# A change to a kernel

A Trainium2 kernel in raw Bass. Each change is traced through the code before it is run; then its result is given, and at the end why.

## The inputs

The reference program's inputs, by name, type and shape:

~~~text
x: float32 [32, 128, 128]
ctx_1024: float32 [32, 77, 128]
L0_attn_Wq: float32 [1024, 128]
L0_attn_Wk: float32 [1024, 128]
L0_attn_Wv: float32 [1024, 128]
L0_attn_Wg: float32 [8, 128]
L0_attn_bg: float32 [8]
L0_attn_Wdl: float32 [96, 128]
L0_attn_Lparam: float32 [8, 12]
L0_attn_Wo: float32 [128, 1024]
L0_attn_ln_g: float32 [128]
L0_attn_ln_b: float32 [128]
L0_xattn_Wq: float32 [128, 128]
L0_xattn_bq: float32 [128]
L0_xattn_Wk: float32 [128, 128]
L0_xattn_bk: float32 [128]
L0_xattn_Wv: float32 [128, 128]
L0_xattn_bv: float32 [128]
L0_xattn_Wo: float32 [128, 128]
L0_xattn_bo: float32 [128]
L0_ffn_norm_weight: float32 [128]
L0_ffn_gate_w: float32 [8, 128]
L0_ffn_w1: float32 [8, 256, 128]
L0_ffn_b1: float32 [8, 256]
L0_ffn_w2: float32 [8, 128, 256]
L0_ffn_b2: float32 [8, 128]
L1_attn_Wqkv: float32 [384, 128]
L1_attn_Wout: float32 [128, 128]
L1_attn_Wpos: float32 [16, 4]
L1_attn_coeffs: float32 [4, 101]
L1_xattn_ln_gamma: float32 [128]
L1_xattn_ln_beta: float32 [128]
L1_xattn_w_q: float32 [128, 1024]
L1_xattn_w_kv: float32 [128, 2048]
L1_xattn_w_out: float32 [1024, 128]
L1_xattn_b_out: float32 [128]
L1_xattn_gate: float32 [1]
L1_ffn_router_w: float32 [16, 128]
L1_ffn_gate_up_proj: float32 [16, 128, 256]
L1_ffn_down_proj: float32 [16, 128, 128]
L1_ffn_shared_gate_w: float32 [512, 128]
L1_ffn_shared_up_w: float32 [512, 128]
L1_ffn_shared_down_w: float32 [128, 512]
~~~

## The kernel

This version passes the check below. Parts that the changes do not touch are left out, as marked.

~~~python
from collections import namedtuple
from contextlib import ExitStack
import numpy as np
import concourse.bass as bass
from concourse import mybir
F32 = mybir.dt.float32
BF16 = mybir.dt.bfloat16
U32 = mybir.dt.uint32
I32 = mybir.dt.int32
ALU = mybir.AluOpType
ACT = mybir.ActivationFunctionType
AX = mybir.AxisListType
P = 128
BATCH = 32
T = 128
D = 128
M = 77
G = 4
# ... lines 19 to 34 left out
        self.engine, self.semaphore, self.i, self.per_group, self.links = engine, semaphore, i, per_group, 0
# ... lines 36 to 44 left out
class Core:
# ... lines 46 to 57 left out
        self.bank = ctx.enter_context(nc.psum_tensor("bank", [P, 8, 512], F32))
    def sbuf(self, name, shape, dtype=F32):
        return self.ctx.enter_context(self.nc.sbuf_tensor(name, shape, dtype))
# ... lines 61 to 63 left out
    def semaphore(self, name):
# ... lines 65 to 78 left out
    def __init__(self, core, sbuf, name, eps=LN_EPS):
        self.core, self.nc, self.eps = core, core.nc, eps
# ... lines 81 to 110 left out
class Norm(Moments):
# ... lines 112 to 129 left out
    def xnT_by_scalar(self, act, i, bank):
        act.wait_ge(self.flipped, at(i, 1, 1))
        self.nc.scalar.copy(self.xnT[:, :], bank[:, :]).then_inc(self.xnT_ready, 1)
class Weights:
    def __init__(self, core):
        self.core, self.loads, self.landed, self.count = core, [], {}, {}
    def load(self, stage, name, shape, source, dtype=F32):
        if stage not in self.landed:
            self.landed[stage] = self.core.ctx.enter_context(self.core.nc.semaphore(f"{stage}_weights_landed"))
            self.count[stage] = 0
        tile = self.core.sbuf(name, shape, dtype)
        self.loads.append((stage, tile, source))
        self.count[stage] += 16
        return tile
    def start_loads(self, sp, wanted):
        for stage, tile, source in self.loads:
            if wanted(stage):
                sp.dma_start(tile[tuple(slice(None) for _ in tile.shape)], source).then_inc(self.landed[stage], 16)
H1 = 8
LEVELS = 8
TB = P // LEVELS
NB = T // TB
# ... lines 152 to 157 stand in the diff
def units_of(b):
    return (3 * (b // 2),) if b % 2 == 0 else (3 * (b // 2) + 1, 3 * (b // 2) + 2)
def early_of(b):
    return 3 * (b // 2) + 1
def late_of(b):
    return 3 * (b // 2) + 2 * (b % 2)
def is_early(u):
    return u % 3 == 1
def batch_of(u):
    return u // 3 * 2 + (1 if u % 3 else 0)
def level_constants():
    band = np.zeros((LEVELS, TB, 2 * T - TB), np.float32)
    for b in range(TB):
        for c in range(2 * T - TB):
            distance = b - (c - (T - TB))
            if 0 <= distance < T:
                band[0 if distance == 0 else int(np.log2(distance)) + 1, b, c] = 1.0
    u, t = np.arange(T)[:, None], np.arange(T)[None, :]
    upto = (u <= t).astype(np.float32)
# ... lines 177 to 191 stand in the diff
    w.s1_wk = w.load("s1_fold", "w_s1_k", [P, H1, D], a["s1_wk"].rearrange(heads, s=P))
    w.s1_wv = w.load("s1_fold", "w_s1_v", [P, H1, D], a["s1_wv"].rearrange(heads, s=P))
    w.s1_woT = w.load("s1_fold", "w_s1_oT", [P, H1, D], a["s1_woT"].rearrange(heads, s=P))
    w.s1_small = w.load("s1_first", "w_s1_small", [P, SMALL], a["s1_small"])
    w.s1_bias = w.load("s1_first", "w_s1_bias", [P, SMALL], a["s1_bias"].unsqueeze(0).to_broadcast([P, SMALL]))
    w.s1_g = w.load("s1", "w_s1_g", [P, D], a["s1_g"].unsqueeze(0).to_broadcast([P, D]))
    w.s1_b = w.load("s1", "w_s1_b", [P, D], a["s1_b"].unsqueeze(0).to_broadcast([P, D]))
# ... lines 199 to 206 stand in the diff
            return local.enter_context(nc.sbuf_tensor(name, shape, dtype))
        stats2 = sbuf("s1_stats2", [P, G, 6])
# ... lines 209 to 222 left out
        qT = sbuf("s1_qT", [P, 3, NB, H1, TB])
        v = sbuf("s1_v", [P, 3, H1 * D])
# ... lines 225 to 237 stand in the diff
        sem = core.plain_semaphore
# ... lines 239 to 245 stand in the diff
        fold_kept = sem("s1_fold_kept")
        stats_ready = sem("s1_stats_ready")
# ... lines 248 to 255 left out
        log_ready = sem("s1_log_ready")
        rates_ready = sem("s1_rates_ready")
# ... lines 258 to 264 stand in the diff
        weight_ready = sem("s1_weight_ready")
        score_done = sem("s1_score_done")
# ... lines 267 to 277 left out
        filled = sem("s1_filled")
        drained = sem("s1_drained")
        bank = core.bank
        LEVEL, SCORE, OUT = 2, 4, 6
        waits.update(x_of=lambda engine, g: engine.wait_ge(x_ready, g + 1),
                     memory=lambda engine: engine.wait_ge(out_done, BATCH),
                     score_banks=lambda pe: pe.wait_ge(aT_ready, UNITS1),
                     work_bank=lambda pe: pe.wait_ge(y_ready, BATCH))
# ... lines 286 to 291 left out
        place = {}
        def take(*user):
# ... lines 294 to 301 stand in the diff
        NORM, SCALE, TURN, SMALLS, MAGNITUDE, SOFT, OPERANDS = -8, -7, -6, -5, -4, -3, -2
        for step in range(FIRST, LAST):
            if 0 <= step < BATCH:
                for u in units_of(step):
                    take("decay", u)
            if 0 <= step + 1 < BATCH:
                for part in ("q", "v"):
                    take(part, step + 1, 0)
                    take(part, step + 1, 1)
            if group_at(step, TURN) is not None:
                take("xnT", group_at(step, TURN))
            if group_at(step, SMALLS) is not None:
                take("small", group_at(step, SMALLS))
            if group_at(step, SOFT) is not None:
                take("sums", group_at(step, SOFT))
# ... lines 317 to 324 left out
        def _(sp):
            def load_x(g):
                if g >= 2:
# ... lines 328 to 337 stand in the diff
                    sp.wait_ge(lam_landed, g * 16 * LEVELS)
                sp.dma_start(scratch[:, :, :], soft[:, :, :, :].rearrange("p l n h -> p l (n h)")).then_inc(spilled, 16)
# ... lines 340 to 342 left out
                for l in range(LEVELS):
                    sp.dma_start(lam[l * TB:(l + 1) * TB, g % 2, :, :, :].rearrange("b a n h -> b a (n h)"),
                                 scratch[:, l, :].rearrange("(a b) c -> b a c", b=TB)).then_inc(lam_landed, 16)
# ... lines 346 to 352 left out
            load_x(0)
            w.start_loads(sp, lambda stage: stage == "s1_first")
# ... lines 355 to 362 stand in the diff
            w.start_loads(sp, lambda stage: stage == "bias")
            rearrange_levels(1)
# ... lines 365 to 378 left out
        def _(pool):
# ... lines 380 to 388 left out
            def level_of(b):
                g, n = b // G, b % G
                pool.wait_ge(lam_landed, (g + 1) * 16 * LEVELS)
                if b >= 2:
                    pool.wait_ge(level_done, max(early_of(b - 2), late_of(b - 2)) + 1)
                nc.gpsimd.tensor_tensor(
                    level[:, b % 2, :, :, :],
# ... lines 396 to 429 stand in the diff
                                        ALU.add).then_inc(variance2_ready, 1)
                pool.wait_ge(variance2_ready, g + 1)
# ... lines 432 to 450 left out
            nc.gpsimd.memset(aT[:, :, :, 0:TH], 0.0).then_inc(corner_cleared, 1)
            for step in range(FIRST, LAST):
                if group_at(step, NORM) is not None:
# ... lines 454 to 461 stand in the diff
                    add_to_x(group_at(step, G + 2))
                if step == BATCH - 4:
# ... lines 464 to 467 left out
        def _(act):
# ... lines 469 to 476 left out
            def decay_of(u):
                act.wait_ge(filled, place["decay", u] + 1)
# ... lines 479 to 482 left out
            def exp_of(u):
                act.wait_ge(drained, place["decay", u] + 1)
                nc.scalar.activation(decay[:, u % 2, :], decay[:, u % 2, :], ACT.Exp, scale=-1.0).then_inc(decay_ready, 1)
            def keep_q(b, c):
                act.wait_ge(filled, place["q", b, c] + 1)
                if b >= 3:
                    act.wait_ge(score_done, max(early_of(b - 3), late_of(b - 3)) + 1)
                nc.scalar.copy(qT[:, b % 3, :, c * (H1 // 2):(c + 1) * (H1 // 2), :].rearrange("p a h b -> p h a b"),
                               bank[:, ring_bank("q", b, c), :].rearrange("p (h a b) -> p h a b", a=NB,
                                                                          b=TB)).then_inc(drained, 1)
            def keep_v(b, c):
# ... lines 494 to 496 left out
                nc.scalar.copy(v[:, b % 3, c * 512:(c + 1) * 512],
                               bank[:, ring_bank("v", b, c), :]).then_inc(drained, 1)
            def keep_xnT(g):
                act.wait_ge(filled, place["xnT", g] + 1)
                if g >= 3:
                    act.wait_ge(score_done, late_of(G * (g - 2) - 1) + 1)
                nc.scalar.copy(xnT[:, g % 3, :], bank[:, ring_bank("xnT", g), :]).then_inc(drained, 1)
            def keep_small(g):
# ... lines 505 to 507 left out
                nc.scalar.copy(raw[:, :, :, :].rearrange("p n l h -> p (n l h)"),
                               bank[:, ring_bank("small", g), 0:G * SMALL]).then_inc(drained, 1)
            def logs_of(g):
                act.wait_ge(magnitude_ready, g + 1)
                nc.scalar.activation(log[:, :, :, :], log[:, :, :, :], ACT.Exp).then_inc(exp_ready, 1)
                act.wait_ge(exp_ready, g + 1)
                nc.scalar.activation(log[:, :, :, :], log[:, :, :, :], ACT.Ln, bias=1.0).then_inc(log_ready, 1)
# ... lines 515 to 522 stand in the diff
                nc.scalar.copy(filtered, bank[0:FILTERS, ring_bank("filtered", 0), 0:SPAN]).then_inc(drained, 1)
            def keep_by_head():
                act.wait_ge(filled, place["by_head", 0] + 1)
                nc.scalar.copy(by_head, bank[0:H, ring_bank("by_head", 0), 0:SPAN]).then_inc(drained, 1)
            def keep_bias(k):
                act.wait_ge(filled, place["bias", k] + 1)
                nc.scalar.copy(w.bias[:, 4 * k:4 * k + 4, :].rearrange("p h t -> p (h t)"),
                               bank[:, ring_bank("bias", k), :]).then_inc(drained, 1)
# ... lines 531 to 566 left out
        def _(dve):
# ... lines 568 to 592 left out
            def magnitude_of(g):
                dve.wait_ge(drained, place["small", g] + 1)
                if g == 0:
                    dve.wait_ge(w.landed["s1_first"], w.count["s1_first"])
                nc.vector.tensor_tensor(
                    pre[:, :, :, :].rearrange("p l n h -> p n l h"), raw[:, :, :, :],
# ... lines 599 to 601 left out
                nc.vector.scalar_tensor_tensor(log[:, :, :, :], pre[:, :, :, :], -1.0, pre[:, :, :, :], ALU.mult,
                                               ALU.min).then_inc(magnitude_ready, 1)
            def soft_of(g):
                dve.wait_ge(log_ready, g + 1)
# ... lines 606 to 618 stand in the diff
                if u >= 2:
                    dve.wait_ge(aT_ready, u - 1)
                nc.vector.tensor_tensor(weight[:, u % 2, :], decay[:, u % 2, :], bank[:, LEVEL + u % 2, :],
                                        ALU.mult).then_inc(weight_ready, 1)
            def product(b, u, into, rows, t):
                return nc.vector.tensor_tensor(
                    aT[into, b % 2, :, t].rearrange("p h (a b) -> p a h b", b=TB),
                    bank[rows, SCORE + u % 2, :].rearrange("p (a h b) -> p a h b", h=H1, b=TB),
                    weight[rows, u % 2, :].rearrange("p (a h b) -> p a h b", h=H1, b=TB), ALU.mult)
            def aT_of(u):
# ... lines 629 to 633 left out
                if is_early(u):
# ... lines 635 to 637 left out
                    product(b, u, slice(0, TH), slice(TH, T), slice(0, TH)).then_inc(aT_ready, 1)
                else:
                    product(b, u, slice(0, P), slice(0, P), slice(TH, T)).then_inc(aT_ready, 1)
# ... lines 641 to 666 left out
            for step in range(FIRST, LAST):
                if group_at(step, G + 2) is not None:
# ... lines 669 to 674 left out
                if group_at(step, G + 1) is not None:
                    moments2_of(group_at(step, G + 1))
                if group_at(step, NORM) is not None:
# ... lines 678 to 683 stand in the diff
                    soft_of(group_at(step, SOFT))
                if step == SOFT:
                    for h in range(H1):
# ... lines 687 to 693 left out
        def _(pe):
# ... lines 695 to 714 left out
            def small_of(g):
                into = fill("small", g)
                if g == 0:
                    pe.wait_ge(w.landed["s1_first"], w.count["s1_first"])
# ... lines 719 to 721 left out
                                            xnT[:, g % 3, n * T:(n + 1) * T], w.s1_small[:, :], start=True, stop=True)
                last.then_inc(filled, 1)
# ... lines 724 to 730 stand in the diff
                for k in range(H1 // 2):
                    last = nc.tensor.matmul(bank[:, into, k * T:(k + 1) * T], qk[:, c * (H1 // 2) + k, :],
                                            xnT[:, b // G % 3, b % G * T:(b % G + 1) * T], start=True, stop=True)
                last.then_inc(filled, 1)
            def value_of(b, c):
                into = fill("v", b, c)
                nc.tensor.matmul(bank[:, into, :], xnT[:, b // G % 3, b % G * T:(b % G + 1) * T],
                                 vo[:, c * (H1 // 2):(c + 1) * (H1 // 2), :].rearrange("p h d -> p (h d)"),
# ... lines 739 to 753 stand in the diff
            def level_part(b, u, a, rows, **position):
                start = T - TB - TB * a
                c = a % (NB // 2)
                return nc.tensor.matmul(
                    bank[rows, LEVEL + u % 2, c * H1 * TB:(c + 1) * H1 * TB],
                    w.band[:, start:start + rows.stop - rows.start],
                    level[:, b % 2, a, :, :].rearrange("p h b -> p (h b)"), start=True, stop=True, **position)
            def level_of(u):
# ... lines 762 to 765 left out
                if is_early(u):
                    for a in range(NB // 2):
# ... lines 768 to 790 left out
            def out_of(b):
                pe.wait_ge(aT_ready, max(early_of(b), late_of(b)) + 1)
# ... lines 793 to 799 left out
            def filters():
                into = fill("filtered", 0)
                pe.wait_ge(w.landed["bias"], w.count["bias"])
# ... lines 803 to 809 left out
            def flip_bias(k):
                into = fill("bias", k)
                pe.wait_ge(bias_landed, 32)
                half, first = k // 2, 4 * (k % 2)
# ... lines 814 to 816 left out
            for step in range(FIRST, LAST):
# ... lines 818 to 839 left out
                if step == SOFT:
                    pe.wait_ge(w.landed["s1_fold"], w.count["s1_fold"])
# ... lines 842 to 856 left out
H = 16
HU = 8
U = G * H // HU
QUADS = 2 * U
SCORE, FLIP, WORK = 0, 4, 6
NORM_FLIP = U - 2
class Softmax:
    def __init__(self, core, sbuf, name, keys, bias=None, shares=False):
        self.core, self.nc, self.keys, self.bias, self.shares = core, core.nc, keys, bias, shares
# ... lines 866 to 882 left out
    def lower_by_vector(self, dve, i, u):
# ... lines 884 to 887 left out
        first = SCORE + 2 * (u % 2)
# ... lines 889 to 941 left out
DH = D // H
LANES = 4
LANE = P // LANES
STEP = LANE + DH
def narrow_constants():
    row = np.arange(P)[:, None] % LANE // DH
# ... lines 948 to 959 left out
def narrow_attention(nc, core, w, s, t, before, stack, ctxT_dram=None, bias=None):
    cross = ctxT_dram is not None
    first = 0 if cross else DENSE_FIRST
    keys = M if cross else T
    scale = float(DH) ** -0.5
    def sbuf(name, shape, dtype=F32):
        return stack.enter_context(nc.sbuf_tensor(s + name, shape, dtype))
# ... lines 967 to 983 left out
    def x_at(b, count=1):
# ... lines 985 to 990 left out
    sem = core.plain_semaphore
# ... lines 992 to 1005 left out
    filled = sem(s + "_filled")
    drained = sem(s + "_drained")
# ... lines 1008 to 1018 left out
    bank = core.bank
    FLIPS, SCORE, WORK = (7, 0, 1), 2, 6
    A, B, OUT = 0, T, slice(2 * T, 2 * T + D)
    scores_read = lowered if cross else biased
    place = {}
    def take(*user):
        place[user] = len(place)
# ... lines 1026 to 1029 left out
    for step in range(BATCH + 1):
# ... lines 1031 to 1033 left out
        for part in range(2):
# ... lines 1035 to 1058 left out
    def by_gpsimd(pool, piece, following=None):
# ... lines 1060 to 1081 left out
        def lower(b):
            for u in range(2):
                pool.wait_ge(peak_ready, 2 * b + u + 1)
                part = p[:, b % 2, HU * u:HU * (u + 1), :]
# ... lines 1086 to 1093 left out
        if piece == "norm":
            pool.wait_ge(w.landed[s], w.count[s])
# ... lines 1096 to 1136 left out
    def by_scalar(act, piece, following=None):
# ... lines 1138 to 1145 left out
        def keep_xnT(g):
            act.wait_ge(filled, place["xn", g] + 1)
            nc.scalar.copy(xnT[:, :], bank[:, flip_bank("xn", g), :]).then_inc(drained, 1)
        def keep_k(g):
# ... lines 1150 to 1155 left out
            else:
                nc.scalar.copy(out, into).then_inc(drained, 1)
# ... lines 1158 to 1177 left out
        def exp_of(b, u):
            part = p[:, b % 2, HU * u:HU * (u + 1), :]
            act.wait_ge(lowered, 2 * b + u + 1)
            nc.scalar.activation(part, part, ACT.Exp).then_inc(exp_ready, 1)
# ... lines 1182 to 1190 left out
        def keep_bias():
            act.wait_ge(filled, place["bias", 0] + 1)
            nc.scalar.copy(bo[:, :], bank[:, flip_bank("bias", 0), 0:D]).then_inc(drained, 1)
# ... lines 1194 to 1196 left out
        if piece == "keys":
            act.wait_ge(w.landed[s], w.count[s])
# ... lines 1199 to 1210 left out
        for step in range(BATCH + 1):
# ... lines 1212 to 1239 left out
    def by_vector(dve, piece, following=None):
# ... lines 1241 to 1259 left out
        def peak_of(b, u):
            if cross:
                part = scores_at(u).rearrange("p g (j m) -> p g j m", m=keys)
                out = peak[:, b % 2, HU * u:HU * (u + 1)].rearrange("p (g j) -> p g j", j=LANES)
            else:
                dve.wait_ge(biased, 2 * b + u + 1)
                part, out = p[:, b % 2, HU * u:HU * (u + 1), :], peak[:, b % 2, HU * u:HU * (u + 1)]
                if b >= 2:
                    dve.wait_ge(lowered, 2 * (b - 2) + u + 1)
            nc.vector.tensor_reduce(out, part, AX.X, ALU.max).then_inc(peak_ready, 1)
# ... lines 1270 to 1298 left out
        if piece == "norm":
            moments_of(0)
            if cross:
                dve.wait_ge(w.landed[s], w.count[s])
# ... lines 1303 to 1311 left out
        for step in range(BATCH + 3):
# ... lines 1313 to 1336 left out
    def by_tensor(pe, piece, following=None):
# ... lines 1338 to 1382 left out
        def flip_p(b, part):
            pe.wait_ge(exp_ready, 2 * b + part + 1)
# ... lines 1385 to 1390 left out
        def weigh(b):
# ... lines 1392 to 1397 left out
            for at_column, of_lane in ((A, lambda r, j: v[0:keys, b % G, r, LANE * j:LANE * (j + 1)]),
                                       (B, lambda r, j: ones[0:keys, LANE * j:LANE * (j + 1)])):
                for j in range(LANES):
                    for r in range(LANES):
                        last = nc.tensor.matmul(
                            bank[LANE * r:LANE * (r + 1), WORK, at_column:at_column + T], of_lane(r, j),
                            pT[0:keys, b % 2, LANES * r + j, :], start=(j == 0), stop=(j == LANES - 1),
                            tile_position=(0, LANE * r))
# ... lines 1406 to 1412 left out
        if piece == "keys":
            pe.wait_ge(w.landed[s], w.count[s])
# ... lines 1415 to 1430 left out
        for step in range(BATCH + 3):
# ... lines 1432 to 1461 left out
    def main(following=None):
        nonlocal p, peak, pT, v, ones, inverse, oT
        with ExitStack() as local:
            def late(name, shape):
                return local.enter_context(nc.sbuf_tensor(s + name, shape, F32))
# ... lines 1467 to 1493 left out
    after = After(x_of=lambda engine, g: engine.wait_ge(x_ready, G * (g + 1)),
                  memory=lambda engine: engine.wait_ge(x_ready, BATCH), score_banks=None, work_bank=None,
                  gather=None, turns=Turns(place, filled, drained, flip_bank, wait_turn))
# ... lines 1497 to 1512 left out
SORTED = GROUPS - DENSE
# ... lines 1514 to 1524 left out
DENSE_FIRST = GROUPS - DENSE
# ... lines 1526 to 1546 left out
def stage3(nc, core, w, a, sorted_dram, done_dram, regions_cleared, before, stack):
    def sbuf(name, shape, dtype=F32):
        return stack.enter_context(nc.sbuf_tensor("s3_" + name, shape, dtype))
# ... lines 1550 to 1565 left out
    where = sbuf("where", [P, G, 8], U32)
# ... lines 1567 to 1573 left out
    chosen = sbuf("chosen", [P, SORTED * G, E3], BF16)
    sums = sbuf("sums", [P, E3])
    running = sbuf("running", [P, SORTED + 1, E3], BF16)
    earlier = sbuf("earlier", [P, P], BF16)
# ... lines 1578 to 1586 left out
    rows = tokens[:, 0:FLIGHTS, :, :].rearrange("p f n d -> p (f n) d")
# ... lines 1588 to 1590 left out
    def sem(name):
        return core.ctx.enter_context(nc.semaphore("s3_" + name))
# ... lines 1593 to 1600 left out
    filled = sem("filled")
    drained = sem("drained")
# ... lines 1603 to 1627 left out
    bank = core.bank
# ... lines 1629 to 1663 left out
    def drained_of(name, g):
        return before.turns.drained if in_front(name, g) else drained
# ... lines 1666 to 1691 left out
    def clear_rows(sp, region, k, done):
        count = (region.stop - region.start) // CLEARINGS3
# ... lines 1694 to 1700 left out
        def load(q):
            for n in range(q * G, (q + 1) * G, 2):
                pair = nc.sync.value_load(pairs_index[0:1, n // 2:n // 2 + 1], min_val=0, max_val=ALL_ROWS ** 2 - 1)
                for k, tile in enumerate((pair & (ALL_ROWS - 1), pair >> ALL_ROWS.bit_length() - 1)):
                    sp.dma_start(rows[:, (n + k) % (FLIGHTS * G), :],
                                 tiles_dram[bass.ds(tile & (ALL_ROWS - 1), 1), :, :].rearrange("k p d -> p (k d)")
                                 ).then_inc(rows_landed[q % FLIGHTS], 16)
# ... lines 1708 to 1775 left out
        for step, g in sent_at(18).items():
# ... lines 1777 to 1836 left out
        if step in (1, 2):
# ... lines 1838 to 2349 left out
    def main(following):
        nonlocal b1_all, b2_all, h, padded, ends, starts, gaps, passed, skipped, owner, owners, owners_index, pairs, pairs_index
        nonlocal place, done
        with ExitStack() as local:
            def late(name, shape, dtype=F32):
                return local.enter_context(nc.sbuf_tensor("s3_" + name, shape, dtype))
# ... lines 2356 to 2394 left out
    after = After(x_of=x_of, memory=lambda engine: engine.wait_ge(core.set_back, 1),
                  score_banks=lambda pe: pe.wait_ge(hT_ready, CHUNKS * UNITS3),
                  work_bank=lambda pe: pe.wait_ge(out_used, LAST), gather=gather,
                  spent=lambda pool: pool.wait_ge(out_used, FIRST + QUADS3), results=late_results)
    return Opening(clear_regions, by_gpsimd, by_scalar, by_vector, by_tensor, main), after
FILTERS, TAPS, RES = 4, 101, 64
SPAN = 2 * T - 1
def ramp_constants():
    signal = np.linspace(0.0, 1.0, RES).astype(np.float32)
    distance = np.abs(np.arange(SPAN) - (T - 1)).astype(np.float32) / np.float32(T - 1)
    row = np.clip(np.round(distance * (RES - 1)).astype(np.int64), 0, RES - 1)
    before = row[None, :] - np.arange(TAPS)[:, None]
# ... lines 2407 to 2414 left out
PAIRS = H * DH5 // P
MP = 80
# ... lines 2417 to 2426 left out
        self.filled = core.plain_semaphore("ring_filled")
        self.drained = core.plain_semaphore("ring_drained")
        self.place = {}
    def take(self, *user):
        self.place[user] = len(self.place)
# ... lines 2432 to 2447 left out
def lane_pieces():
    lanes = [[] for _ in range(LANES)]
    for k in range(TILES5 * LANES):
        head, row = divmod(LANE * k, MP)
# ... lines 2452 to 2457 left out
def stage5(nc, core, w, ctxT_dram, route, x_from):
    with ExitStack() as local:
        def sbuf(name, shape, dtype=F32):
            return local.enter_context(nc.sbuf_tensor(name, shape, dtype))
# ... lines 2462 to 2478 left out
        def values(b, tiles):
            first = tiles[0] % H1
            return folded_away[b % 2 * 2 + tiles[0] // H1][:, first:first + len(tiles), :]
        sem = core.plain_semaphore
# ... lines 2483 to 2507 left out
        bank = core.bank
        ring = route.ring
        take, ring_bank, place, filled, drained = ring.take, ring.bank, ring.place, ring.filled, ring.drained
# ... lines 2511 to 2515 left out
        for step in range(BATCH + 1):
# ... lines 2517 to 2548 left out
        def _(pool):
            x_from(pool)
            pool.wait_ge(w.landed["s5"], w.count["s5"])
            pool.wait_ge(w.landed["s6"], w.count["s6"])
# ... lines 2553 to 2569 left out
            def share(b, u):
                pool.wait_ge(inverse_ready, 2 * b + u + 1)
                heads = slice(HU * u, HU * (u + 1))
                part = p[:, b % 2, heads, 0:M]
# ... lines 2574 to 2593 left out
        def _(act):
            x_from(act)
            act.wait_ge(w.landed["s5"], w.count["s5"])
            act.wait_ge(w.landed["s6"], w.count["s6"])
# ... lines 2598 to 2603 left out
            def keep_key(g, h):
# ... lines 2605 to 2607 left out
                nc.scalar.copy(kT[:, g % 2, h, :], bank[:, ring_bank("k", g, h), 0:GM]).then_inc(drained, 1)
            def keep_values(b, q):
# ... lines 2610 to 2612 left out
                nc.scalar.copy(values(b, BANKS5[q]).rearrange("p j d -> p (j d)"),
                               bank[:, ring_bank("v", b, q), 0:len(BANKS5[q]) * D]).then_inc(drained, 1)
            def keep_pT(b, q):
# ... lines 2616 to 2619 left out
                nc.scalar.copy(pT[:, b % 2, tiles[0]:tiles[0] + len(tiles), :].rearrange("p j t -> p (j t)"),
                               bank[:, ring_bank("p", b, q), 0:len(tiles) * T]).then_inc(drained, 1)
            def exp_of(b, u):
                part = p[:, b % 2, HU * u:HU * (u + 1), 0:M]
                act.wait_ge(lowered, 2 * b + u + 1)
                nc.scalar.activation(part, part, ACT.Exp).then_inc(exp_ready, 1)
# ... lines 2626 to 2653 left out
        def _(dve):
            x_from(dve)
            dve.wait_ge(w.landed["s5"], w.count["s5"])
            dve.wait_ge(w.landed["s6"], w.count["s6"])
# ... lines 2658 to 2743 left out
        def _(pe):
            x_from(pe)
            pe.wait_ge(w.landed["s5"], w.count["s5"])
            pe.wait_ge(w.landed["s6"], w.count["s6"])
            def fold(k, left, right, folded):
                for pair in range(H // 4):
                    for e in range(2):
                        c, rows = H // 4 * k + pair, slice(DH5 * e, DH5 * (e + 1))
                        last = nc.tensor.matmul(fold_bank(2 * k + e)[:, pair, :], left[rows, c % PAIRS, :],
                                                right[rows, c % PAIRS, :], start=True, stop=True,
                                                tile_position=(DH5 * e, 0))
# ... lines 2755 to 2857 left out
    w.earlier = w.load("s6", "w_earlier", [P, P], a["earlier"])
# ... lines 2859 to 2861 left out
class Routing:
    def __init__(self, core, w, stack, sorted_dram, regions_cleared):
        self.core, self.nc, self.w, self.sorted_dram = core, core.nc, w, sorted_dram
        self.regions_cleared = regions_cleared
        def sbuf(name, shape, dtype=F32):
            return stack.enter_context(core.nc.sbuf_tensor("s6_" + name, shape, dtype))
        def sem(name):
            return core.plain_semaphore("s6_" + name)
# ... lines 2870 to 2876 left out
        self.where = sbuf("where", [P, G, 8], U32)
        self.index = sbuf("index", [P, BATCH])
        self.score = sbuf("score", [P, G])
        self.chosen = sbuf("chosen", [P, BATCH, E6], BF16)
        self.sums = sbuf("sums", [P, E6])
# ... lines 2882 to 2884 left out
        self.earlier = sbuf("earlier", [P, P], BF16)
        self.before = sbuf("before", [P, BATCH, E6])
# ... lines 2887 to 2934 left out
    def by_vector(self, dve, step):
        nc, w = self.nc, self.w
        for g, k in self.phases(step):
# ... lines 2938 to 2957 left out
            if k == 4:
# ... lines 2959 to 2970 left out
                nc.vector.tensor_copy(self.index[:, batches], self.where[:, :, 0]).then_inc(self.index_ready, 1)
# ... lines 2972 to 2984 left out
            if k == 6:
                dve.wait_ge(self.ring.drained, self.ring.place["before", g] + 1)
# ... lines 2987 to 3029 left out
    def by_scalar(self, act, step):
        nc, bank, ring = self.nc, self.core.bank, self.ring
        for g, k in self.phases(step):
            if k == 2:
                act.wait_ge(ring.filled, ring.place["xnT", g] + 1)
                nc.scalar.copy(self.xnT(g), bank[:, ring.bank("xnT", g), :]).then_inc(ring.drained, 1)
# ... lines 3036 to 3047 left out
            if k == 5:
                act.wait_ge(ring.filled, ring.place["before", g] + 1)
                nc.scalar.copy(self.before[:, g * G:(g + 1) * G, :].rearrange("p n e -> p (n e)"),
                               bank[:, ring.bank("before", g), 0:G * E6]).then_inc(ring.drained, 1)
    def by_tensor(self, pe, step):
        nc, bank, ring = self.nc, self.core.bank, self.ring
# ... lines 3054 to 3083 left out
def stage6(nc, core, w, route, out, sorted_dram, done_dram, x_from):
    with ExitStack() as local:
        def sbuf(name, shape, dtype=F32):
            return local.enter_context(nc.sbuf_tensor(name, shape, dtype))
# ... lines 3088 to 3093 left out
        rows = sbuf("s6_rows", [P, TILES6, D])
# ... lines 3095 to 3098 left out
        place = sbuf("s6_place", [P, BATCH, E6])
# ... lines 3100 to 3108 left out
        sem = core.plain_semaphore
# ... lines 3110 to 3123 left out
        bank, ring = core.bank, route.ring
# ... lines 3125 to 3129 left out
        UNITS = {BATCH + 3: 3, BATCH + 5: 1, BATCH + 7: 1, BATCH + 8: 7}
        FIRST_SHARED = sum(UNITS.values())
        def units_in(step):
            first = sum(n for s, n in UNITS.items() if s < step)
# ... lines 3134 to 3138 left out
        for step in range(BATCH + 2, LAST):
# ... lines 3140 to 3157 left out
            def load(q):
                for n in range(q * G, (q + 1) * G, 2):
                    pair = nc.sync.value_load(pairs_index[0:1, n // 2:n // 2 + 1], min_val=0, max_val=ALL_ROWS ** 2 - 1)
                    for k, tile in enumerate((pair & (ALL_ROWS - 1), pair >> ALL_ROWS.bit_length() - 1)):
                        sp.dma_start(rows[:, n + k, :], tiles_dram[bass.ds(tile & (ALL_ROWS - 1), 1), :, :].rearrange(
                            "k p d -> p (k d)")).then_inc(rows_landed[q], 16)
# ... lines 3164 to 3195 left out
        def _(act):
# ... lines 3197 to 3203 left out
            def keep_rows(q):
# ... lines 3205 to 3207 left out
                nc.scalar.copy(rowsT[:, q % 2, :], bank[:, ring.bank("rows", q), :]).then_inc(ring.drained, 1)
# ... lines 3209 to 3215 left out
            def keep_hidden(q):
# ... lines 3217 to 3219 left out
                nc.scalar.copy(hiddenT[:, q % 2, :], bank[:, ring.bank("hidden", q), :]).then_inc(ring.drained, 1)
# ... lines 3221 to 3351 left out
        def _(pe):
# ... lines 3353 to 3425 left out
            for q in range(QUADS6):
# ... lines 3427 to 3431 left out
                if q:
                    expert_down(q - 1, before)
                expert_flip(q)
                before, now = now, later
            expert_down(QUADS6 - 1, before)
            for s in range(FIRST_SHARED, GROUPS * SHARED):
                shared_chunk(s)
            shared_down(GROUPS - 1)
def laid_out(inputs):
# ... lines 3441 to 3447 stand in the diff
    out["s1_small"] = np.concatenate([f["L0_attn_Wg"], levels]).T
    out["s1_bias"] = np.concatenate([f["L0_attn_bg"], f["L0_attn_Lparam"][:, :LEVELS].T.reshape(-1)])
    out["s1_g"], out["s1_b"] = f["L0_attn_ln_g"], f["L0_attn_ln_b"]
    out["flip"] = np.eye(P, dtype=np.float32)[::-1]
    out["ctxT"] = f["ctx_1024"].reshape(BATCH * M, D).T
# ... lines 3453 to 3457 left out
    out["s3_w1T"] = f["L0_ffn_w1"].reshape(E3 * HID, D).T
    out["s3_b1T"] = f["L0_ffn_b1"].reshape(E3 * CHUNKS, P).T
    out["s3_w2T"] = f["L0_ffn_w2"].transpose(0, 2, 1).reshape(E3 * HID, D)
    out["s3_b2"], out["s3_b1"] = f["L0_ffn_b2"], f["L0_ffn_b1"].reshape(-1)
# ... lines 3462 to 3478 left out
def program(nc, a, out):
# ... lines 3480 to 3483 left out
    with ExitStack() as ctx:
        core = Core(nc, ctx)
# ... lines 3486 to 3494 left out
        with nc.Block() as block:
# ... lines 3496 to 3516 left out
            def _(sp):
                for stage in w.landed:
                    sp.wait_ge(w.landed[stage], w.count[stage])
# ... lines 3520 to 3529 left out
~~~

## The check

Each version is built for the chip and then run in the instruction-level simulator with its race detector on. The run must end, and the outputs must be finite and agree with the reference within bounds. A version can fail by a data race, a semaphore race, a deadlock, NaN or inf, wrong values, a read of memory that it has not written, or a refusal by the build. The simulator fills memory that was never written with NaN and refuses most reads of bytes that still belong to an earlier tile. The race detector takes semaphore waits and drains, with what follows from them, as order. Queue order serves between TensorE's matmuls and transposes, except in the row-tile case below; on another engine it does not order a compute instruction's write after an earlier compute instruction's read, whatever the distance. It also counts as data races, when nothing orders them, two engines on one PSUM bank and 32-partition quadrant, reads included; two matmuls from different row tiles of one tiling mode into one bank and quadrant; and two Pool instructions in which different Q7 cores both read or both write the same 16 partitions, the cores being counted from each operand's start partition. A wait on an engine's compute instruction covers its earlier compute instructions. Most reads of SBUF or PSUM bytes last written under another tensor's name are refused, padding included.

## Change 1, to the kernel above

~~~diff
--- before.py
+++ after.py
@@ -152,6 +152,12 @@
 SMALL = H1 + LEVELS * H1
 HALF = NB // 2 * H1 * TB
 PAIR = G * H1
+PAIRS = BATCH // 2
+PARTS = 3
+PH = 2 * H1
+KEY_ROW = 4 * PH
+ROWS = KEY_ROW + PARTS * PH
+COPIES = ROWS // PH
 RINGED = (0, 1, 7)
 TH = T // 2
 UNITS1 = 3 * BATCH // 2
@@ -177,15 +183,14 @@
     own = np.tile(np.eye(TB, dtype=np.float32), (LEVELS, 1))
     return band.reshape(P, 2 * T - TB), upto, own
 def decay_constants():
-    n, h = np.arange(PAIR) // H1, np.arange(PAIR) % H1
-    of_batch = (n[:, None] == np.arange(G)[None, :]).astype(np.float32)
+    row = np.arange(ROWS)
+    copy, n, h = row // PH, row % PH // H1, row % H1
+    of_batch = (n[:, None] == np.arange(2)[None, :]).astype(np.float32)
     of_head = (h[:, None] == np.arange(H1)[None, :]).astype(np.float32)
-    chosen = np.repeat(of_batch[:, :, None], T, axis=2).reshape(PAIR, G * T)
-    spread = np.broadcast_to(of_head[:, None, :, None], (PAIR, NB // 2, H1, TB)).reshape(PAIR, HALF)
-    early = np.concatenate([np.repeat(of_batch, TH, axis=1), np.zeros((PAIR, G * TH), np.float32)], axis=1)
-    stationary = np.concatenate([early, 0 * chosen, chosen, 0 * chosen])
-    moving = np.concatenate([0 * spread, spread] * 2)
-    return stationary, moving, np.tile(of_batch, (4, 1)), np.tile(-of_head, (4, 1))
+    sign = np.where(copy < PARTS, -1.0, np.where(row < KEY_ROW, 0.0, 1.0)).astype(np.float32)
+    part = copy % 4
+    before = np.stack([-(part >= 1).astype(np.float32), -(part >= 2).astype(np.float32)], axis=1)
+    return np.concatenate([of_batch, of_head * sign[:, None], before], axis=1)
 def stage1_weights(w, a):
     heads = "(h s) d -> s h d"
     w.s1_wq = w.load("s1_fold", "w_s1_q", [P, H1, D], a["s1_wq"].rearrange(heads, s=P))
@@ -199,8 +204,7 @@
     w.band = w.load("s1", "w_band", [P, 2 * T - TB], a["band"])
     w.upto = w.load("s1_first", "w_upto", [P, T], a["upto"])
     w.own = w.load("s1", "w_own", [P, TB], a["own"])
-    w.s1_of_batch = w.load("s1", "w_s1_of_batch", [P, G], a["s1_of_batch"])
-    w.s1_minus_head = w.load("s1", "w_s1_minus_head", [P, H1], a["s1_minus_head"])
+    w.s1_rows = w.load("s1_first", "w_s1_rows", [ROWS, 2 + H1 + 2], a["s1_rows"])
 def stage1(nc, core, w, a, scratch, bias_dram, waits, following):
     with ExitStack() as local:
         def sbuf(name, shape, dtype=F32):
@@ -225,13 +229,17 @@
         raw = sbuf("s1_raw", [P, G, 1 + LEVELS, H1])
         pre = sbuf("s1_pre", [P, 1 + LEVELS, G, H1])
         log = sbuf("s1_log", [P, 1 + LEVELS, G, H1])
-        rates = sbuf("s1_rates", [P, 4, PAIR])
+        rates = sbuf("s1_rates", [P, 2, COPIES, PH])
         soft = sbuf("s1_soft", [P, LEVELS, G, H1])
         lam = sbuf("s1_lam", [P, 2, NB, G, H1])
         level = sbuf("s1_level", [P, 2, NB, H1, TB])
-        sums = sbuf("s1_sums", [P, T])
-        stationary = sbuf("s1_chosen_rows", [P, 2, G, T])
-        moving = sbuf("s1_spread_rows", [P, 2, HALF])
+        sums = sbuf("s1_sums", [ROWS, 2, T])
+        first_part = sbuf("s1_first_part", [ROWS, 2, T], BF16)
+        rest = sbuf("s1_rest", [ROWS, 2, T])
+        next_part = sbuf("s1_next_part", [ROWS, 2, T], BF16)
+        parts = sbuf("s1_parts", [ROWS, 2, T], BF16)
+        stationary = sbuf("s1_chosen_rows", [ROWS, 2, 2 * TH + 2 * T], BF16)
+        moving = sbuf("s1_spread_rows", [ROWS, 2, 2, HALF], BF16)
         decay = sbuf("s1_decay", [P, 2, HALF])
         weight = sbuf("s1_weight", [P, 2, HALF])
         aT = sbuf("s1_aT", [P, 2, H1, T])
@@ -239,7 +247,13 @@
         constants_ready = sem("s1_constants_ready")
         corner_cleared = sem("s1_corner_cleared")
         x_landed = [sem(f"s1_x_landed{k}") for k in range(2)]
-        constants_landed = sem("s1_constants_landed")
+        rows_ready = sem("s1_rows_ready")
+        first_part_ready = sem("s1_first_part_ready")
+        rest_ready = sem("s1_rest_ready")
+        next_part_ready = sem("s1_next_part_ready")
+        parts_ready = sem("s1_parts_ready")
+        columns_ready = sem("s1_columns_ready")
+        moving_ready = sem("s1_moving_ready")
         bias_spilled = sem("s1_bias_spilled")
         bias_landed = sem("s1_bias_landed")
         fold_done = sem("s1_fold_done")
@@ -258,7 +272,6 @@
         soft_ready = sem("s1_soft_ready")
         spilled = sem("s1_spilled")
         lam_landed = sem("s1_lam_landed")
-        operands_ready = sem("s1_operands_ready")
         decay_ready = sem("s1_decay_ready")
         level_ready = sem("s1_level_ready")
         level_done = sem("s1_level_done")
@@ -294,8 +307,10 @@
             place[user] = len(place)
         def ring_bank(*user):
             return RINGED[place[user] % len(RINGED)]
-        def early_columns(g):
-            return stationary[:, g % 2, :, :].rearrange("p n t -> p (n t)")[:, 0:G * TH]
+        of_batch, of_head = w.s1_rows[:, 0:2], w.s1_rows[:, 2:2 + H1]
+        def columns_of(rows, k, early):
+            columns = stationary[rows, k, 0:2 * TH] if early else stationary[rows, k, 2 * TH:]
+            return columns.rearrange("p (n t) -> p n t", n=2)
         def group_at(step, phase):
             g, rest = divmod(step - phase, G)
             return g if rest == 0 and 0 <= g < GROUPS else None
@@ -328,10 +343,6 @@
                     sp.wait_ge(x_landed[g % 2], g // 2 * 16)
                 sp.dma_start(core.x[:, g * G:(g + 1) * G, :],
                              a["x"][g * G:(g + 1) * G, :, :].rearrange("n t d -> t n d")).then_inc(x_landed[g % 2], 16)
-            def load_constants(k):
-                sp.dma_start(stationary[:, k, :, :].rearrange("p n t -> p (n t)"),
-                             a["s1_stationary"]).then_inc(constants_landed, 16)
-                sp.dma_start(moving[:, k, :], a["s1_moving"]).then_inc(constants_landed, 16)
             def rearrange_levels(g):
                 sp.wait_ge(soft_ready, g + 1)
                 if g:
@@ -355,8 +366,6 @@
             load_x(1)
             w.start_loads(sp, lambda stage: stage == "s1_fold")
             w.start_loads(sp, lambda stage: stage == "s1")
-            load_constants(0)
-            load_constants(1)
             rearrange_levels(0)
             for g in range(2, GROUPS):
                 load_x(g)
@@ -396,34 +405,18 @@
                     lam[:, g % 2, :, n, :].unsqueeze(3).to_broadcast([P, NB, H1, TB]),
                     w.own[:, :].unsqueeze(1).unsqueeze(1).to_broadcast([P, NB, H1, TB]),
                     ALU.mult).then_inc(level_ready, 1)
-            def operands_of(g):
-                pool.wait_ge(drained, place["sums", g] + 1)
-                if g == 0:
-                    pool.wait_ge(constants_landed, 64)
-                    pool.wait_ge(w.landed["s1"], w.count["s1"])
-                if g >= 2:
-                    pool.wait_ge(filled, place["decay", late_of(G * (g - 1) - 1)] + 1)
-                for half in range(2):
-                    rows = slice(2 * half * PAIR, (2 * half + 1) * PAIR)
-                    t = slice(half * (T // 2), (half + 1) * (T // 2))
-                    shape = [PAIR, NB // 2, H1, TB]
-                    nc.gpsimd.tensor_tensor(
-                        moving[rows, g % 2, :].rearrange("p (a h b) -> p a h b", h=H1, b=TB),
-                        sums[rows, t].rearrange("p (a b) -> p a b", b=TB).unsqueeze(2).to_broadcast(shape),
-                        w.s1_minus_head[rows, :].unsqueeze(1).unsqueeze(3).to_broadcast(shape),
-                        ALU.mult).then_inc(operands_ready, 1)
-                    pool.wait_ge(operands_ready, 4 * g + half + 1)
-                for half in range(2):
-                    rows = slice((2 * half + 1) * PAIR, (2 * half + 2) * PAIR)
-                    if half:
-                        columns, to = stationary[rows, g % 2, :, :], T
-                    else:
-                        columns, to = early_columns(g)[rows, :].rearrange("p (n t) -> p n t", t=TH), TH
-                    nc.gpsimd.tensor_tensor(
-                        columns, sums[rows, 0:to].unsqueeze(1).to_broadcast([PAIR, G, to]),
-                        w.s1_of_batch[rows, :].unsqueeze(2).to_broadcast([PAIR, G, to]),
-                        ALU.mult).then_inc(operands_ready, 1)
-                    pool.wait_ge(operands_ready, 4 * g + half + 3)
+            def operands_of(j):
+                pool.wait_ge(parts_ready, j // 2 + 1)
+                pool.wait_ge(w.landed["s1_first"], w.count["s1_first"])
+                if j >= 2:
+                    pool.wait_ge(filled, place["decay", late_of(2 * j - 3)] + 1)
+                rows = slice(0, KEY_ROW)
+                shape = [KEY_ROW, NB, H1, TB]
+                nc.gpsimd.tensor_tensor(
+                    moving[rows, j % 2, :, :].rearrange("p f (a h b) -> p (f a) h b", h=H1, b=TB),
+                    parts[rows, j % 2, :].rearrange("p (a b) -> p a b", b=TB).unsqueeze(2).to_broadcast(shape),
+                    of_head[rows, :].unsqueeze(1).unsqueeze(3).to_broadcast(shape),
+                    ALU.mult).then_inc(moving_ready, 1)
             def rstd2_of(g):
                 pool.wait_ge(moments2_ready, g + 1)
                 nc.gpsimd.tensor_tensor(variance2[:, :], moments2[:, :, 1], core.eps[LN_EPS][:, :],
@@ -454,8 +447,8 @@
                     rstd_of(group_at(step, NORM))
                 if 0 <= step + 1 < BATCH:
                     level_of(step + 1)
-                if group_at(step, OPERANDS) is not None:
-                    operands_of(group_at(step, OPERANDS))
+                if step % 2 == 0 and 0 <= step - OPERANDS < BATCH:
+                    operands_of((step - OPERANDS) // 2)
                 if group_at(step, G + 1) is not None:
                     rstd2_of(group_at(step, G + 1))
                 if group_at(step, G + 2) is not None:
@@ -515,8 +508,9 @@
             def keep_sums(g):
                 act.wait_ge(filled, place["sums", g] + 1)
                 if g:
-                    act.wait_ge(operands_ready, 4 * g)
-                nc.scalar.copy(sums[:, :], bank[:, ring_bank("sums", g), 0:T]).then_inc(drained, 1)
+                    act.wait_ge(parts_ready, g)
+                nc.scalar.copy(sums[:, :, :].rearrange("p j t -> p (j t)"),
+                               bank[0:ROWS, ring_bank("sums", g), 0:2 * T]).then_inc(drained, 1)
             def keep_filtered():
                 act.wait_ge(filled, place["filtered", 0] + 1)
                 act.wait_ge(fold_kept, H1)
@@ -606,13 +600,52 @@
                 if g:
                     dve.wait_ge(filled, place["sums", g - 1] + 1)
                     dve.wait_ge(spilled, g * 16)
-                shape = [P, 4, PAIR]
-                nc.vector.scalar_tensor_tensor(
-                    rates[:, :, :], pre[:, 0, :, :].rearrange("p n h -> p (n h)").unsqueeze(1).to_broadcast(shape), 0.0,
-                    log[:, 0, :, :].rearrange("p n h -> p (n h)").unsqueeze(1).to_broadcast(shape), ALU.max,
-                    ALU.add).then_inc(rates_ready, 1)
+                shape = [P, COPIES, PH]
+                for j in range(2):
+                    n = slice(2 * j, 2 * j + 2)
+                    last = nc.vector.scalar_tensor_tensor(
+                        rates[:, j, :, :], pre[:, 0, n, :].rearrange("p n h -> p (n h)").unsqueeze(1).to_broadcast(shape),
+                        0.0, log[:, 0, n, :].rearrange("p n h -> p (n h)").unsqueeze(1).to_broadcast(shape),
+                        ALU.max, ALU.add)
+                last.then_inc(rates_ready, 1)
                 nc.vector.scalar_tensor_tensor(soft[:, :, :, :], pre[:, 1:, :, :], 0.0, log[:, 1:, :, :], ALU.max,
                                                ALU.add).then_inc(soft_ready, 1)
+            def constant_rows():
+                dve.wait_ge(w.landed["s1_first"], w.count["s1_first"])
+                for k in range(2):
+                    rows = slice(0, KEY_ROW)
+                    for early, to in ((True, TH), (False, T)):
+                        nc.vector.tensor_copy(columns_of(rows, k, early),
+                                              of_batch[rows, :].unsqueeze(2).to_broadcast([KEY_ROW, 2, to]))
+                    rows = slice(KEY_ROW, ROWS)
+                    nc.vector.tensor_copy(
+                        moving[rows, k, :, :].rearrange("p f (a h b) -> p (f a) h b", h=H1, b=TB),
+                        of_head[rows, :].unsqueeze(1).unsqueeze(3).to_broadcast(
+                            [ROWS - KEY_ROW, NB, H1, TB])).then_inc(rows_ready, 1)
+            def parts_of(g):
+                dve.wait_ge(drained, place["sums", g] + 1)
+                nc.vector.tensor_copy(first_part[:, :, :], sums[:, :, :]).then_inc(first_part_ready, 1)
+                dve.wait_ge(first_part_ready, g + 1)
+                nc.vector.scalar_tensor_tensor(rest[:, :, :], first_part[:, :, :], w.s1_rows[:, 2 + H1:3 + H1],
+                                               sums[:, :, :], ALU.mult, ALU.add).then_inc(rest_ready, 1)
+                dve.wait_ge(rest_ready, g + 1)
+                nc.vector.tensor_copy(next_part[:, :, :], rest[:, :, :]).then_inc(next_part_ready, 1)
+                dve.wait_ge(next_part_ready, g + 1)
+                if g:
+                    dve.wait_ge(moving_ready, 2 * g)
+                nc.vector.scalar_tensor_tensor(parts[:, :, :], next_part[:, :, :], w.s1_rows[:, 3 + H1:4 + H1],
+                                               rest[:, :, :], ALU.mult, ALU.add).then_inc(parts_ready, 1)
+            def columns_of_keys(j):
+                dve.wait_ge(parts_ready, j // 2 + 1)
+                if j >= 2:
+                    dve.wait_ge(filled, place["decay", late_of(2 * j - 3)] + 1)
+                rows = slice(KEY_ROW, ROWS)
+                for early, to in ((True, TH), (False, T)):
+                    shape = [ROWS - KEY_ROW, 2, to]
+                    last = nc.vector.tensor_tensor(
+                        columns_of(rows, j % 2, early), parts[rows, j % 2, 0:to].unsqueeze(1).to_broadcast(shape),
+                        of_batch[rows, :].unsqueeze(2).to_broadcast(shape), ALU.mult)
+                last.then_inc(columns_ready, 1)
             def weight_of(u):
                 dve.wait_ge(decay_ready, u + 1)
                 dve.wait_ge(level_done, u + 1)
@@ -678,6 +711,12 @@
                     moments_of(group_at(step, NORM))
                 if group_at(step, SCALE) is not None:
                     shift_of(group_at(step, SCALE))
+                if step == SCALE:
+                    constant_rows()
+                if group_at(step, OPERANDS) is not None:
+                    parts_of(group_at(step, OPERANDS))
+                if step % 2 == 0 and 0 <= step - OPERANDS < BATCH:
+                    columns_of_keys((step - OPERANDS) // 2)
                 if group_at(step, MAGNITUDE) is not None:
                     magnitude_of(group_at(step, MAGNITUDE))
                 if group_at(step, SOFT) is not None:
@@ -724,7 +763,11 @@
             def sums_of(g):
                 into = fill("sums", g)
                 pe.wait_ge(rates_ready, g + 1)
-                nc.tensor.matmul(bank[:, into, 0:T], rates[:, :, :].rearrange("p r c -> p (r c)"), w.upto[:, :], start=True, stop=True).then_inc(filled, 1)
+                for j in range(2):
+                    last = nc.tensor.matmul(bank[0:ROWS, into, j * T:(j + 1) * T],
+                                            rates[:, j, :, :].rearrange("p r c -> p (r c)"), w.upto[:, :],
+                                            start=True, stop=True)
+                last.then_inc(filled, 1)
             def query_of(b, c):
                 into = fill("q", b, c)
                 pe.wait_ge(drained, place["xnT", b // G] + 1)
@@ -739,15 +782,16 @@
                                  start=True, stop=True).then_inc(filled, 1)
             def logdecay_of(u, into):
                 b = batch_of(u)
-                g, n = b // G, b % G
-                if is_early(u):
-                    rows, columns = slice(0, 2 * PAIR), early_columns(g)[0:2 * PAIR, (n - 1) * TH:(n + 1) * TH]
-                else:
-                    rows, columns = slice(2 * PAIR, 4 * PAIR), stationary[2 * PAIR:4 * PAIR, g % 2, n, :]
-                nc.tensor.matmul(bank[:, into, :], columns, moving[rows, g % 2, :], start=True, stop=True,
-                                 tile_position=(rows.start, 0)).then_inc(filled, 1)
+                j, n = b // 2, b % 2
+                first = 0 if is_early(u) else 2 * TH + n * T
+                columns = stationary[:, j % 2, first:first + P]
+                half = 0 if is_early(u) else 1
+                nc.tensor.matmul(bank[:, into, :], columns, moving[:, j % 2, half, :], start=True,
+                                 stop=True).then_inc(filled, 1)
             def logdecays_of(b):
-                pe.wait_ge(operands_ready, 4 * (b // G + 1))
+                pe.wait_ge(rows_ready, 2)
+                pe.wait_ge(columns_ready, b // 2 + 1)
+                pe.wait_ge(moving_ready, b // 2 + 1)
                 banks = [(u, fill("decay", u)) for u in units_of(b)]
                 for u, into in banks:
                     logdecay_of(u, into)
@@ -3441,7 +3485,7 @@
     f = {k: np.asarray(v) for k, v in inputs.items()}
     band, upto, own = level_constants()
     out = {"x": f["x"], "band": band, "upto": upto, "own": own}
-    out["s1_stationary"], out["s1_moving"], out["s1_of_batch"], out["s1_minus_head"] = decay_constants()
+    out["s1_rows"] = decay_constants()
     out["s1_wq"], out["s1_wk"], out["s1_wv"] = f["L0_attn_Wq"], f["L0_attn_Wk"], f["L0_attn_Wv"]
     out["s1_woT"] = f["L0_attn_Wo"].T
     levels = f["L0_attn_Wdl"].reshape(H1, -1, D)[:, :LEVELS].transpose(1, 0, 2).reshape(LEVELS * H1, D)
~~~

### Trace

1. Diff inventory, in order.
   - Constants: PARTS=3, PH=16, KEY_ROW=64, ROWS=112, COPIES=7.
   - `decay_constants` now returns one [112, 12] fp32 array.
   - Weights `s1_of_batch` and `s1_minus_head` (stage "s1") go; `w.s1_rows` (stage "s1_first") comes.
   - Buffers: `rates`, `sums`, `stationary` and `moving` are reshaped, the last two to bf16. `first_part`, `rest`, `next_part` and `parts` are new.
   - Semaphores: `constants_landed` and `operands_ready` go, seven come.
   - `columns_of` replaces `early_columns`; `load_constants` goes from SP.
   - Pool `operands_of` goes from per group to per pair j, and its waits change.
   - ACT `keep_sums` waits on `parts_ready` and copies 112x256.
   - DVE: `soft_of` makes two rates writes; `constant_rows`, `parts_of` and `columns_of_keys` are new.
   - PE: `sums_of` has two matmuls; `logdecay_of` uses K=112; the waits of `logdecays_of` change.
   - `laid_out` supplies `s1_rows`.

2. Shapes. LEVELS=8, TB=16, NB=8, HALF=512. `stationary` has 2*64+2*128=384 columns. Early reads 0:128; late reads 128+128n for n=0,1, ending at 384. `moving[:, j%2, half, :]` is 512 wide, one bank. `(f a)` merges strides 512 and 128 with a=4, so the merge is regular and gives [64,8,8,16]. `rates[:, j]` is 7*16=112 columns, in the order copy, n, h of `row // PH, row % PH // H1, row % H1`. All agree.

3. Arithmetic. Copies 0 to 2 have sign -1, copy 3 sign 0, copies 4 to 6 sign +1, with part 0,1,2 for 4,5,6. Part 0 keeps bf16(s), part 1 bf16(s-bf16(s)), part 2 the remaining residue. The sum holds about 24 bits. Query rows give -S_t and key rows +S_u, the signs of the old `-of_head` and chosen rows. Copy 3 is finite times zero. The early unit of odd b takes both batches' first key halves with query half 0, as the old (n-1)*TH slice did. Values hold.

4. Does PE read anything unwritten? `constant_rows` writes stationary rows 0:64, all 384 columns, and moving rows 64:112, both halves, for k=0,1; `rows_ready` reaches 2. Pool writes moving rows 0:64 and DVE writes stationary rows 64:112 before `moving_ready` and `columns_ready` reach j+1. All 112 rows are covered in both slots.

5. Slot reuse, j=2: both writers wait for `filled` past `late_of(1)`=2, the last unit of pair 0. For j=15 it is `late_of(27)`=41, the last unit of pair 13. Those matmuls are the last readers of slot j%2.

6. Could `parts_of(g)` overwrite `parts` under a reader? For g=1 it waits `moving_ready` >= 2, so Pool's j=0,1 are done. DVE's own read in `columns_of_keys(1)` precedes the first-part copy, and `dve.wait_ge(first_part_ready, g + 1)` covers earlier DVE instructions. The same wait covers `rest` and `next_part`. `first_part`'s reader is covered by the preceding group's later `next_part_ready` wait. ACT's rewrite of `sums` waits `parts_ready` >= g, after both sums readers. Closed.

7. Progress. `parts_of(g)` runs at step 4g-2, `columns_of_keys(j)` and `operands_of(j)` at 2j-2, PE's pair j at step 2j. The slot wait at step 2j-2 concerns PE work of step 2j-3, and `parts_of(g)` needs Pool's j=2g-1 from step 4g-4. The printed lines form no cycle; some PE and DVE step bodies are left out.

8. Legality. DVE operands starting at partition 64 span 48 partitions, and both tensor inputs of `columns_of_keys` start there. Pool touches SBUF only, from partition 0. Both matmul operands are bf16 and the output is fp32. `sums_of` puts two start=True matmuls in disjoint columns of one bank, with no accumulation left open. SBUF: old 4096+4096+512+512+48=9264 bytes, new 1536+4096+1024+512+1024+512+512+896+48=10160 bytes, growth 896. The total cannot be formed. Net semaphores are +5.

9. Waits removed with Pool's old block. The old lines were `pool.wait_ge(constants_landed, 64)` and `pool.wait_ge(w.landed["s1"], w.count["s1"])` at g == 0. The first goes with its DMAs. The second is replaced by a wait on "s1_first", which suffices for `w.s1_rows`. Did another Pool read rest on the "s1" wait?

10. Stage "s1" still holds `w.own`, `w.band`, `w.s1_g` and `w.s1_b`. Pool's `level_of(b)` reads `w.own[:, :]`. Its printed body waits `lam_landed` and, from b=2, `level_done`; neither is `w.landed["s1"]`. Formerly `operands_of(0)` ran at step -2 and `level_of(0)` at step -1, so the "s1" wait stood just ahead on Pool's queue. Now step -2 waits only for `parts_ready` >= 1 and "s1_first".

11. Is `w.own`'s landing ordered by another chain? `lam_landed` >= 128 counts lam DMAs that SP issued after the "s1" loads. In the printed SP lines up to the first lam DMAs SP waits on `soft_ready` and spills, never on "s1" landing. The Trainium skill's DMA page says completion is not FIFO per issuing engine. `parts_ready` comes through DVE, ACT and PE: the printed waits there are "s1_first" and, on PE at SOFT, "s1_fold". No printed edge reaches "s1" by a wait on its own semaphore. Pool's left-out setup (432 to 450) could hold such a wait, but the printed lines show none.

12. The same removal affects PE: `level_part` reads `w.band`, and the old `operands_ready` wait carried Pool's "s1" wait to it. Of the weight landings, the new `operands_of` itself waits only for "s1_first" before `moving_ready`. The lines of PE's `level_of` that could wait directly are left out.

13. Weighing. Arithmetic, slot reuse, initial writes and legality close. What stays open is Pool's read of `w.own` in `level_of(0)` against its load DMA, with Pool's only printed "s1" wait removed. By then the data has probably landed in time, so values would look right, but an order-based detector should object. The forecast is a data race between the `w_own` load and Pool's level multiply; a wait in an unseen line is the main way to a pass.

Verdict before the run: it fails with a data race (chance of passing: 27 in 100).

### Result

The version passed the check. It also gave the right result on a Trainium2 chip.

## Why change 1 passed

A near version failed with a data race:

~~~text
RaceCondition: Serialization hazard (Pool instruction with Q7 core 4 reading SBUF partitions 64-79 then Pool instruction with Q7 core 0 reading SBUF partitions 64-79): the earlier instruction is Pool instruction #22 and engine Pool is only synchronized with Pool instructions through #20 when the current instruction issues; two Q7 cores both reading, or both writing, the same 16 SBUF partitions at the same time can corrupt data and hang the Pool engine (seen on trn2 hardware). Make the Pool engine wait for the earlier instruction's completion before it issues the current one.
Earlier instruction:
[cut]
~~~

From that version to this one (the hunks that bear on the fault; 4 others are left out):

~~~diff
--- before.py
+++ after.py
@@ -410,11 +411,4 @@
                 if j >= 2:
                     pool.wait_ge(filled, place["decay", late_of(2 * j - 3)] + 1)
-                rows = slice(KEY_ROW, ROWS)
-                for k, (early, to) in enumerate(((True, TH), (False, T))):
-                    shape = [ROWS - KEY_ROW, 2, to]
-                    nc.gpsimd.tensor_tensor(
-                        columns_of(rows, j % 2, early), parts[rows, j % 2, 0:to].unsqueeze(1).to_broadcast(shape),
-                        of_batch[rows, :].unsqueeze(2).to_broadcast(shape), ALU.mult).then_inc(operands_ready, 1)
-                    pool.wait_ge(operands_ready, 3 * j + k + 1)
                 rows = slice(0, KEY_ROW)
                 shape = [KEY_ROW, NB, H1, TB]
@@ -639,7 +633,18 @@
                 dve.wait_ge(next_part_ready, g + 1)
                 if g:
-                    dve.wait_ge(operands_ready, 6 * g)
+                    dve.wait_ge(moving_ready, 2 * g)
                 nc.vector.scalar_tensor_tensor(parts[:, :, :], next_part[:, :, :], w.s1_rows[:, 3 + H1:4 + H1],
                                                rest[:, :, :], ALU.mult, ALU.add).then_inc(parts_ready, 1)
+            def columns_of_keys(j):
+                dve.wait_ge(parts_ready, j // 2 + 1)
+                if j >= 2:
+                    dve.wait_ge(filled, place["decay", late_of(2 * j - 3)] + 1)
+                rows = slice(KEY_ROW, ROWS)
+                for early, to in ((True, TH), (False, T)):
+                    shape = [ROWS - KEY_ROW, 2, to]
+                    last = nc.vector.tensor_tensor(
+                        columns_of(rows, j % 2, early), parts[rows, j % 2, 0:to].unsqueeze(1).to_broadcast(shape),
+                        of_batch[rows, :].unsqueeze(2).to_broadcast(shape), ALU.mult)
+                last.then_inc(columns_ready, 1)
             def weight_of(u):
                 dve.wait_ge(decay_ready, u + 1)
@@ -711,4 +716,6 @@
                 if group_at(step, OPERANDS) is not None:
                     parts_of(group_at(step, OPERANDS))
+                if step % 2 == 0 and 0 <= step - OPERANDS < BATCH:
+                    columns_of_keys((step - OPERANDS) // 2)
                 if group_at(step, MAGNITUDE) is not None:
                     magnitude_of(group_at(step, MAGNITUDE))
~~~

The riskiest place is the Pool engine's choice of start partition. Cores are counted from an operand's start, so a 128-partition operand starting at 0 puts core 4 on partitions 64-79, and one starting at 64 puts core 0 there. The message states the rule: two Q7 cores both reading, or both writing, the same 16 partitions need a completion wait between them.

In the near version `operands_of` began with `rows = slice(KEY_ROW, ROWS)`, start 64. Its `pool.wait_ge(operands_ready, 3 * j + k + 1)` came only after each key-row instruction. The message shows Pool synchronized only through #20, so nothing ordered the completion of #22 before the later instruction. It does not name the lines; the second instruction is likely the first key-row multiply, and #22 some start-0 Pool instruction before it.

In this version Pool's `operands_of` keeps only `rows = slice(0, KEY_ROW)`, four cores on their ordinary partitions, and the key rows go to DVE in `columns_of_keys`. `columns_ready` and `moving_ready` hand both halves to PE.

The original kernel also used start 64, but its first instruction there started at 0 and was followed by `pool.wait_ge(operands_ready, 4 * g + half + 1)`, which also covered everything earlier on Pool.

The trace in hindsight. The forecast was wrong. Steps 11 and 13 went wrong: "No printed edge reaches "s1"" was taken as a likely fault. The removed `pool.wait_ge(w.landed["s1"], w.count["s1"])` was taken to be probably the only order for `w.own`. Step 12 only noted the same removal for `w.band` and left it open. The race detector passed this version, so both reads are ordered. Step 11 itself had named unprinted setup as a possible place; that made it an open question, not a leading fault.

Step 8 came nearest with "Pool touches SBUF only, from partition 0", but treated it as operand legality. It never asked which Q7 cores the removed start-32, start-64 and start-96 instructions used, or what the removed waits between them had protected. The check's own text gives the rule, and `rows = slice(0, KEY_ROW)` beside DVE's `rows = slice(KEY_ROW, ROWS)` shows how the risk is avoided.

The byte sums (9264, 10160, growth 896), the slot waits and the +5 semaphores recount correctly.

To carry over. When a change moves or removes Pool instructions on partition slices, compare each operand's start partition with those of earlier Pool instructions not yet waited for: different starts can put two Q7 cores on the same 16 partitions. A removed load wait is a finding only where the reader's remaining waits are all printed and none of them proves that the load has landed.
